# A change to a kernel

A Trainium2 kernel in raw Bass. Each change is traced through the code before it is run; then its result is given, and at the end why.

## The inputs

From the reference program:

~~~python
kernel_name = 'mk_cond_resid_d2_seqx_r4_108ae1'
~~~

The reference program's inputs, by name, type and shape:

~~~text
x: float32 [8, 256, 1024]
condB_coeff: float32 [8]
itok_B_6_15: int32 [8]
mask_Bx4096x4096_ik1: int32 [8, 1024, 1024]
L0_cond_W: float32 [1024, 1024]
L0_cond_b: float32 [1024]
L1_cond_base_weight: float32 [1024, 1024]
L1_cond_base_bias: float32 [1024]
L1_cond_lora_A_w: float32 [32, 16, 1024]
L1_cond_lora_B_w: float32 [32, 1024, 16]
~~~

## The kernel

This version passes the check below. Parts that the changes do not touch are left out, as marked.

~~~python
from contextlib import ExitStack
import concourse.bass as bass
from concourse import mybir
F32 = mybir.dt.float32
F32R = mybir.dt.float32r
I32 = mybir.dt.int32
ALU = mybir.AluOpType
ACT = mybir.ActivationFunctionType
P = 128
Q = 32
HALF = 512
def two_layer_kernel(nc, x, coeff, ids, mask, W0, b0, W1, b1, lora_a, lora_b, out):
    NB, S, D = x.shape
    NL, R, _ = lora_a.shape
    KT = D // P
    TG = HALF // P
    ST = S // P
    NS = NB * KT
    MS = 4
    WS = 3
    W0S = 3
    W1S = 3
    assert (NB, S, D, R) == (8, 256, 1024, 16) and NB * R == P
    Z0, L1B, HB, TB = 0, 4, 6, (5, 7)
# ... lines 25 to 34 left out
    WR = R + D + R
    EDGES = (0, 352, 696, D + R)
    ZB = ((0, 2, 3), (1, 6, 7))
    number = {u[:3]: n for n, u in enumerate(units)}
    def w1_place(c):
        return c if c < 3 else (c - 3) % 2
    def w1_last(c):
        return c - 3 if c < 5 else c - 2
    def copied(u):
        return sum(v[0] == "w0" for v in units[:u + 1])
    def parted(u):
        return sum(v[0] in ("w1", "a", "b") for v in units[:u + 1])
    def x_split(b, g):
        return 4 + 2 * (b - 1) + 2 - g
    def first_split(st, g):
        return 2 * st + g + 1
    def first_lo_split(st, g):
        return 2 * g + st + 1
    def l1_bank(n):
        if n < KT:
            return TB[0] if n == 0 else L1B
        return L1B + n % 2
    def z_cut(b, j):
        g = j if b % 2 == 0 else 2 - j
        lo, hi = EDGES[g], EDGES[g + 1]
        if b % 2 == 0:
            skip = R if j == 0 else 0
            return slice(lo, hi), slice(skip, hi - lo), slice(lo + skip - R, hi - R), slice(0, R)
        end = hi - R if j == 0 else hi
        return slice(R + lo, R + hi), slice(0, end - lo), slice(lo, end), slice(hi - lo - R, hi - lo)
    def sums_before(b):
        return 4 + 6 * (b - 1) if b else 0
    def moves_before(b):
        return 2 + 3 * (b - 1) if b else 0
    def stores_before(b):
        return 2 + 3 * (b - 1) if b else 0
    LAST = ((0, 0), (1, 0), (0, 1), (0, 2), (1, 1), (1, 2))
    HELD = ((1, 1), (1, 2))
    def sum_at(b, t):
        return LAST[t] if b == NB - 1 else divmod(t, 3)
    def h_hi_before(b):
        return 3 + 2 * (b - 1) if b else 0
    with ExitStack() as ctx:
        def sb(name, shape, dt=F32):
            return ctx.enter_context(nc.sbuf_tensor(name, shape, dt))
        def sem(name):
            return ctx.enter_context(nc.semaphore(name))
# ... lines 82 to 84 left out
        whi = sb("whi", [P, WS, KT, P], F32R)
        wlo = sb("wlo", [P, WS, KT, P], F32R)
        wm = sb("wm", [P, MS, D])
        xraw_at = nc.sbuf_base
        xraw = sb("xraw", [P, S // Q, S])
        xrows = nc.alloc_sbuf_tensor_at("xrows", [P, ST, D], F32, offset=xraw_at)
        xt_at = nc.sbuf_base
        xt = sb("xt", [P, TG, S])
        zeros = nc.alloc_sbuf_tensor_at("zeros", [P, HALF], F32R, offset=xt_at)
        xhl_at = nc.sbuf_base
        xhl = sb("xhl", [P, 2, KT, 2 * S], F32R)
        w0raw = nc.alloc_sbuf_tensor_at("w0raw", [P, W0S, D], F32, offset=xhl_at + KT * 2 * S * 4)
        bsort = nc.alloc_sbuf_tensor_at("bsort", [P, KT, P], F32, offset=xhl_at + KT * 2 * S * 4 + W0S * D * 4)
        yhl = sb("yhl", [P, 2, 2 * S], F32R)
        ysum_at = nc.sbuf_base
        ysum = sb("ysum", [P, 2, S])
        b0row = nc.alloc_sbuf_tensor_at("b0row", [KT, P], F32, offset=ysum_at)
        zst_at = nc.sbuf_base
        zst = sb("zst", [P, ST, D])
        w1raw = [nc.alloc_sbuf_tensor_at(f"w1raw{s}", [P, KT, P], F32, offset=zst_at + s * 4096 if s < 2 else xt_at) for s in range(W1S)]
        braw_at = nc.sbuf_base
        braw = sb("braw", [P, D])
        h_rows = nc.alloc_sbuf_tensor_at("h_rows", [Q, ST, P], F32, offset=braw_at)
        bt_at = nc.sbuf_base
        bt = sb("bt", [P, D], F32R)
        araw = nc.alloc_sbuf_tensor_at("araw", [P, D], F32, offset=bt_at)
        ht = sb("ht", [P, S], F32R)
        at = sb("at", [P, KT, 2 * P], F32R)
# ... lines 113 to 117 left out
        ident = sb("ident", [P, P])
        b0col = sb("b0col", [P, KT])
# ... lines 120 to 124 left out
        ps = ctx.enter_context(nc.psum_tensor("ps", [P, 8, HALF], F32))
# ... lines 126 to 146 left out
        b0_turned = sem("b0_turned")
        b0_moved = sem("b0_moved")
# ... lines 149 to 156 left out
        x_hi = sem("x_hi")
        x_lo = sem("x_lo")
        first_made = sem("first_made")
        first_hi = sem("first_hi")
        first_lo = sem("first_lo")
        w_made = sem("w_made")
        w_hi = sem("w_hi")
        w_lo = sem("w_lo")
        l1_done = sem("l1_done")
        y_half = sem("y_half")
        y_made = sem("y_made")
        y_hi = sem("y_hi")
        y_lo = sem("y_lo")
        l2_done = sem("l2_done")
# ... lines 171 to 180 left out
        def part_views(u, part):
            kind, c, h, bank = units[u]
            src = ps[:, bank, :]
            if kind == "w1":
                return (w1hi, w1lo)[part][:, c, R + h * HALF:R + (h + 1) * HALF], src
            if kind == "a":
                dst = at[:, 4 * h:4 * h + 4, :].rearrange("p k (b two r) -> p k b two r", b=NB, two=2)
                return dst[:, :, :, part, :], src.rearrange("p (k b r) -> p k b r", k=4, b=NB)
            dst = bhl[:, part, :].rearrange("p (m o) -> p o m", o=KT)[:, 4 * h:4 * h + 4, :]
            return dst, src.rearrange("p (o m) -> p o m", o=4)
        @block.sync
        def _(sp):
            def load_mask(n):
                b, c = divmod(n, KT)
                s = n % MS
                if n >= MS:
                    sp.wait_ge(w_lo, n - MS + 1)
                src = mask[b].rearrange("(p k) o -> p k o", k=KT)[:, :, c * P:(c + 1) * P]
                dst = wm[:, s, :].bitcast(I32).rearrange("p (k o) -> p k o", k=KT)
                sp.dma_start(dst, src).then_inc(mask_in[s], 16)
            def load_x(b):
                if b == 1:
                    sp.wait_ge(unit_turned, number["x", 1, 1] + 1)
                else:
                    sp.wait_ge(x_turned, 2 * (b - 1))
                for r in range(S // Q):
                    src = x[b, r * Q:(r + 1) * Q, :].rearrange("q (a f) -> a q f", f=S)
                    sp.dma_start(xraw[:, r, :], src).then_inc(x_in, 16)
            def load_rows(st):
                sp.dma_start(xrows[:, st, :], x[0, st * P:(st + 1) * P, :]).then_inc(rows_in[st], 16)
            def load_b0():
                sp.dma_start(b0row[:, :], b0.rearrange("(c p) -> c p", p=P)).then_inc(b0_in, 16)
            def load_b1():
                sp.dma_start(b1raw[:, :], b1.rearrange("(e o) -> e o", e=1)).then_inc(b1_in, 16)
            def load_w0(c):
                s = c % W0S
                if c >= W0S:
                    sp.wait_ge(unit_turned, number["w0", c - W0S, 1] + 1)
                sp.dma_start(w0raw[:, s, :], W0[c * P:(c + 1) * P, :]).then_inc(w0_in[c], 16)
            def load_w1(c):
                if c == 2:
                    sp.wait_ge(unit_turned, number["w0", 1, 0] + 1)
                elif c > 2:
                    sp.wait_ge(unit_turned, number["w1", w1_last(c), 1] + 1)
                src = W1.rearrange("(m p) k -> p m k", p=P)[:, :, c * P:(c + 1) * P]
                sp.dma_start(w1raw[w1_place(c)][:, :, :], src).then_inc(w1_in[c], 16)
            def read_names(adapters):
                return [sp.value_load(id_row[0:1, e:e + 1], min_val=0, max_val=NL - 1) for e in adapters]
            def load_a(adapters):
                for e in adapters:
                    src = lora_a[bass.ds(names[e], 1)].rearrange("e r d -> (e r) d")
                    sp.dma_start(araw[e * R:(e + 1) * R, :], src).then_inc(a_in, 16)
            def load_b(adapters):
                for e in adapters:
                    src = lora_b[bass.ds(names[e], 1)].rearrange("e (p o) r -> (e p) (o r)", p=P)
                    sp.dma_start(braw[:, e * P:(e + 1) * P], src).then_inc(b_in, 16)
            def move_bias():
                sp.wait_ge(consts_set, 3)
                sp.wait_ge(bias_hi, 1)
                sp.dma_start(bt[80:81, :].bitcast(F32), b1hi[:, :].bitcast(F32)).then_inc(bias_moved, 16)
                sp.wait_ge(bias_lo, 1)
                sp.dma_start(bt[81:82, :].bitcast(F32), b1lo[:, :].bitcast(F32)).then_inc(bias_moved, 16)
            def load_bt(b):
                if b == 0:
                    sp.wait_ge(parts_lo, parted(number["b", 0, 1]))
                else:
                    sp.wait_ge(z_done, sums_before(b))
                rows = slice(b * R, (b + 1) * R)
                for r in range(0, 80, R):
                    sp.dma_start(bt[r:r + R, :].bitcast(F32), bhl[rows, 0, :].bitcast(F32)).then_inc(bt_in, 16)
                sp.dma_start(bt[96:96 + R, :].bitcast(F32), bhl[rows, 1, :].bitcast(F32)).then_inc(bt_in, 16)
            def store_z(b, q):
                st = q // 2 if b == 0 else q // 3
                if q % 2 == 0:
                    sp.wait_ge(z_moved_act, moves_before(b) + q // 2 + 1)
                else:
                    sp.wait_ge(z_moved_dve, moves_before(b) + q // 2 + 1)
                cols = slice(q % 2 * HALF, (q % 2 + 1) * HALF) if b == 0 else z_cut(b, q % 3)[2]
                sp.dma_start(out[b, st * P:(st + 1) * P, cols], zst[:, st, cols]).then_inc(z_stored[st], 16)
            def store_last(t):
                st, j = LAST[t]
                if t % 2 == 0 or t == 3:
                    sp.wait_ge(z_moved_act, moves_before(NB - 1) + (1 if t == 0 else 2))
                if t % 2 == 1:
                    sp.wait_ge(z_moved_dve, moves_before(NB - 1) + t // 2 + 1)
                cols = z_cut(NB - 1, j)[2]
                if t == 3:
                    other = z_cut(NB - 1, LAST[2][1])[2]
                    cols = slice(min(cols.start, other.start), max(cols.stop, other.stop))
                sp.dma_start(out[NB - 1, st * P:(st + 1) * P, cols], zst[:, st, cols]).then_inc(z_stored[st], 16)
# ... lines 271 to 326 left out
        def _(pool):
            def eye_w0(c):
                s = c % W0S
                pool.wait_ge(w0_in[c], 16)
                diag = w0raw[:, s, c * P:(c + 1) * P]
                nc.gpsimd.tensor_tensor(diag, diag, ident[:, :], ALU.add).then_inc(w0_eyed, 1)
            def eye_w1(c):
                pool.wait_ge(w1_in[c], 16)
                diag = w1raw[w1_place(c)][:, c, :]
                nc.gpsimd.tensor_tensor(diag, diag, ident[:, :], ALU.add).then_inc(w1_eyed, 1)
            def bias_parts():
                pool.wait_ge(b1_in, 16)
                nc.gpsimd.tensor_copy(b1hi[:, :], b1raw[:, :]).then_inc(bias_hi, 1)
                pool.wait_ge(bias_hi, 1)
                nc.gpsimd.tensor_tensor(b1lo[:, :], b1raw[:, :], b1hi[:, :].bitcast(F32), ALU.subtract).then_inc(bias_lo, 1)
            def clear_bt():
                pool.wait_ge(unit_turned, number["a", 0, 1] + 1)
                nc.gpsimd.memset(bt[:, :].bitcast(F32), 0.0).then_inc(consts_set, 1)
            def sort_b():
                pool.wait_ge(b_in, 16 * NB)
                nc.gpsimd.tensor_copy(bsort[:, :, :].rearrange("p o (b r) -> p o b r", b=NB),
                                      braw[:, :].rearrange("p (b o r) -> p o b r", b=NB, o=KT)).then_inc(b_sorted, 1)
            def place_a(b):
                if b == 1:
                    pool.wait_ge(parts_lo, parted(number["a", 0, 1]))
                elif b >= 3:
                    pool.wait_ge(l2_done, KT * (b - 1))
                slot = 0 if b % 2 == 0 else R + D
                for part, row in enumerate((w1hi, w1lo)):
                    nc.gpsimd.tensor_copy(row[:, :, slot:slot + R],
                                          at[:, :, (2 * b + part) * R:(2 * b + part + 1) * R].bitcast(F32)).then_inc(a_placed, 1)
            nc.gpsimd.memset(zeros[:, :].bitcast(F32), 0.0).then_inc(consts_set, 1)
            nc.gpsimd.memset(ht[:, :].bitcast(F32), 1.0).then_inc(consts_set, 1)
            nc.gpsimd.memset(ident[:, :], 0.0).then_inc(ident_set, 1)
            pool.wait_ge(ident_set, 1)
            nc.gpsimd.affine_select(out=ident[:, :], in_=ident[:, :], compare_op=ALU.not_equal, fill=1.0, base=0,
# ... lines 363 to 390 left out
        def _(act):
            def copy_w0(c, h):
                u = number["w0", c, h]
                act.wait_ge(unit_turned, u + 1)
                nc.scalar.activation(w0t[:, c, 4 * h:4 * h + 4, :],
                                     ps[:, units[u][3], :].rearrange("p (t o) -> p t o", t=TG),
                                     ACT.Copy).then_inc(w0_copied, 1)
            def split_hi(kind, c, h):
                u = number[kind, c, h]
                act.wait_ge(unit_turned, u + 1)
                if kind == "b":
                    act.wait_ge(bias_moved, 32)
                dst, src = part_views(u, 0)
                nc.scalar.activation(dst, src, ACT.Copy).then_inc(parts_hi, 1)
            def chunk_hi(n):
                act.wait_ge(w_made, n + 1)
                if n >= WS:
                    act.wait_ge(l1_done, n - WS + 1)
                b = n // KT
                nc.scalar.activation(whi[:, n % WS, :, :], wm[:, n % MS, :].rearrange("p (k o) -> p k o", k=KT),
                                     ACT.Identity, bias=cs_minus[:, b:b + 1]).then_inc(w_hi, 1)
            def half_chunk_hi(n, g):
                if g == 0:
                    act.wait_ge(first_made, n + 1)
                else:
                    act.wait_ge(w_made, n + 1)
                k = slice(g * TG, (g + 1) * TG)
                op = nc.scalar.activation(whi[:, n, k, :], wm[:, n, g * HALF:(g + 1) * HALF].rearrange("p (k o) -> p k o", k=TG),
                                          ACT.Identity, bias=cs_minus[:, 0:1])
                if g == 0:
                    op.then_inc(first_hi, 1)
                else:
                    op.then_inc(w_hi, 1)
            def rows_hi(b, g):
                act.wait_ge(x_turned, 2 * (b - 1) + 2 - g)
                if b == 1 and g == 1:
                    act.wait_ge(unit_turned, max(number["w0", 5, 1], number["b", 0, 1]) + 1)
                elif b == 1:
                    act.wait_ge(unit_turned, number["w0", KT - 1, 1] + 1)
                if b >= 2:
                    act.wait_ge(l1_done, KT * (b - 1))
                nc.scalar.activation(xhl[:, b % 2, g * TG:(g + 1) * TG, 0:S], xt[:, :, :], ACT.Copy).then_inc(x_hi, 1)
            def first_rows_hi(st, g):
                u = number["x", st, g]
                act.wait_ge(unit_turned, u + 1)
                nc.scalar.activation(xhl[:, 0, g * TG:(g + 1) * TG, st * P:(st + 1) * P],
                                     ps[:, units[u][3], :].rearrange("p (k m) -> p k m", k=TG),
                                     ACT.Copy).then_inc(x_hi, 1)
            def half_y(n):
                act.wait_ge(l1_done, n + 1)
                if n == 0:
                    act.wait_ge(b0_moved, 1)
                if n >= 2:
                    act.wait_ge(y_lo, n - 1)
                nc.scalar.activation(ysum[:, n % 2, :], ps[:, l1_bank(n), S:2 * S], ACT.Identity,
                                     bias=b0col[:, n % KT:n % KT + 1]).then_inc(y_half, 1)
            def y_parts_hi(n):
                act.wait_ge(y_made, n + 1)
                if n >= 2:
                    act.wait_ge(l2_done, n - 1)
                nc.scalar.activation(yhl[:, n % 2, 0:S], ysum[:, n % 2, :], ACT.Copy).then_inc(y_hi, 1)
            def first_h_parts_hi():
                act.wait_ge(h_done, 1)
                act.wait_ge(consts_set, 2)
                nc.scalar.activation(ht[0:2 * R, :], ps[0:2 * R, HB, 0:S], ACT.Copy).then_inc(h_hi, 1)
                nc.scalar.activation(ht[64:64 + R, :], ps[0:R, HB, S:2 * S], ACT.Copy).then_inc(h_hi, 1)
                act.wait_ge(h_hi, 1)
                nc.scalar.activation(ht[96:96 + R, :], ht[0:R, :].bitcast(F32), ACT.Copy).then_inc(h_hi, 1)
            def h_parts_hi(b):
                act.wait_ge(h_turned, b)
                act.wait_ge(h_cleared, 1)
                act.wait_ge(z_done, sums_before(b))
                nc.scalar.activation(ht[0:R, :], h_rows[0:R, :, :].rearrange("r t m -> r (t m)"), ACT.Copy).then_inc(h_hi, 1)
                act.wait_ge(h_hi, h_hi_before(b) + 1)
                nc.scalar.activation(ht[96:96 + R, :], ht[0:R, :].bitcast(F32), ACT.Copy).then_inc(h_hi, 1)
            def first_move_z(st):
                act.wait_ge(z_done, 2 * st + 1)
                nc.scalar.activation(zst[:, st, 0:HALF], ps[:, Z0 + 2 * st, :], ACT.Copy).then_inc(z_moved_act, 1)
            def move_z(b, t):
                st, j = sum_at(b, t)
                act.wait_ge(z_done, sums_before(b) + t + 1)
                act.wait_ge(z_stored[st], 16 * stores_before(b))
                _, cut, cols, _ = z_cut(b, j)
                nc.scalar.activation(zst[:, st, cols], ps[:, ZB[st][j], cut], ACT.Copy).then_inc(z_moved_act, 1)
# ... lines 475 to 480 left out
            first_rows_hi(0, 0)
            half_chunk_hi(0, 1)
            first_rows_hi(0, 1)
            first_rows_hi(1, 0)
            first_rows_hi(1, 1)
            copy_w0(1, 0)
            copy_w0(1, 1)
            half_chunk_hi(1, 0)
            half_chunk_hi(1, 1)
            half_y(0)
            y_parts_hi(0)
            split_hi("w1", 0, 0)
            split_hi("w1", 0, 1)
            for n in range(1, KT):
                if n + 1 < KT:
                    copy_w0(n + 1, 0)
                    copy_w0(n + 1, 1)
                if n == 3:
                    y_parts_hi(2)
                half_y(n)
                if n in (4, 5):
                    split_hi("b", 0, n - 4)
                chunk_hi(n + 1)
                if n != 2:
                    y_parts_hi(n)
                split_hi("w1", n, 0)
                split_hi("w1", n, 1)
                if n == 2:
                    split_hi("a", 0, 0)
                    split_hi("a", 0, 1)
                if n in (5, 6):
                    rows_hi(1, 6 - n)
            for n in range(KT, NS):
                b, c = divmod(n, KT)
# ... lines 515 to 540 left out
        def _(dve):
            def split_lo(kind, c, h):
                u = number[kind, c, h]
                dve.wait_ge(parts_hi, parted(u))
                hi, src = part_views(u, 0)
                lo, _ = part_views(u, 1)
                nc.vector.tensor_tensor(lo, src, hi.bitcast(F32), ALU.subtract).then_inc(parts_lo, 1)
            def turn_rows(b, g):
                dve.wait_ge(x_in, 128 * b)
                dve.wait_ge(x_lo, x_split(b, g) - 1)
                if b == 1:
                    dve.wait_ge(unit_turned, number["w1", 2, 1] + 1)
                nc.vector.transpose(xt[:, :, :].rearrange("p t (n q) -> p n t q", q=Q),
                                    xraw[:, :, :].rearrange("p n (i k) -> p n k i", k=KT)[:, :, g * TG:(g + 1) * TG, :]).then_inc(x_turned, 1)
            def rows_lo(b, g):
                dve.wait_ge(x_hi, x_split(b, g))
                k = slice(g * TG, (g + 1) * TG)
                nc.vector.tensor_tensor(xhl[:, b % 2, k, S:2 * S], xt[:, :, :], xhl[:, b % 2, k, 0:S].bitcast(F32),
                                        ALU.subtract).then_inc(x_lo, 1)
            def first_rows_lo(st, g):
                u = number["x", st, g]
                dve.wait_ge(x_hi, first_split(st, g))
                k = slice(g * TG, (g + 1) * TG)
                nc.vector.tensor_tensor(xhl[:, 0, k, S + st * P:S + (st + 1) * P],
                                        ps[:, units[u][3], :].rearrange("p (k m) -> p k m", k=TG),
                                        xhl[:, 0, k, st * P:(st + 1) * P].bitcast(F32), ALU.subtract).then_inc(x_lo, 1)
            def make_w(n):
                b, c = divmod(n, KT)
                dve.wait_ge(mask_in[n % MS], 16 * (n // MS + 1))
                if b == 0:
                    dve.wait_ge(w0_copied, 2 * (c + 1))
                chunk = wm[:, n % MS, :]
                nc.vector.scalar_tensor_tensor(chunk, chunk.bitcast(I32), cs_twice[:, b:b + 1], w0t[:, c, :, :].rearrange("p k o -> p (k o)"),
                                               ALU.mult, ALU.add).then_inc(w_made, 1)
            def chunk_lo(n):
                dve.wait_ge(w_hi, n + 1)
                s = n % WS
                b = n // KT
                nc.vector.scalar_tensor_tensor(wlo[:, s, :, :], wm[:, n % MS, :].rearrange("p (k o) -> p k o", k=KT),
                                               cs_minus[:, b:b + 1], whi[:, s, :, :].bitcast(F32),
                                               ALU.add, ALU.subtract).then_inc(w_lo, 1)
            def half_make_w(n, g):
                dve.wait_ge(mask_in[n], 16)
                dve.wait_ge(w0_copied, 2 * n + g + 1)
                half = wm[:, n, g * HALF:(g + 1) * HALF]
                op = nc.vector.scalar_tensor_tensor(half, half.bitcast(I32), cs_twice[:, 0:1],
                                                    w0t[:, n, g * TG:(g + 1) * TG, :].rearrange("p k o -> p (k o)"), ALU.mult, ALU.add)
                if g == 0:
                    op.then_inc(first_made, 1)
                else:
                    op.then_inc(w_made, 1)
            def half_chunk_lo(n, g):
                if g == 0:
                    dve.wait_ge(first_hi, n + 1)
                else:
                    dve.wait_ge(w_hi, n + 1)
                k = slice(g * TG, (g + 1) * TG)
                op = nc.vector.scalar_tensor_tensor(wlo[:, n, k, :], wm[:, n, g * HALF:(g + 1) * HALF].rearrange("p (k o) -> p k o", k=TG),
                                                    cs_minus[:, 0:1], whi[:, n, k, :].bitcast(F32), ALU.add, ALU.subtract)
                if g == 0:
                    op.then_inc(first_lo, 1)
                else:
                    op.then_inc(w_lo, 1)
            def move_b0():
                dve.wait_ge(b0_turned, 1)
                nc.vector.tensor_copy(b0col[:, :], ps[:, L1B, 0:KT]).then_inc(b0_moved, 1)
            def make_y(n):
                dve.wait_ge(y_half, n + 1)
                row = ysum[:, n % 2, :]
                nc.vector.tensor_tensor(row, ps[:, l1_bank(n), 0:S], row, ALU.add).then_inc(y_made, 1)
            def y_parts_lo(n):
                dve.wait_ge(y_hi, n + 1)
                nc.vector.tensor_tensor(yhl[:, n % 2, S:2 * S], ysum[:, n % 2, :], yhl[:, n % 2, 0:S].bitcast(F32),
                                        ALU.subtract).then_inc(y_lo, 1)
            def first_h_parts_lo():
                dve.wait_ge(h_hi, 2)
                nc.vector.tensor_tensor(ht[32:32 + 2 * R, :], ps[0:2 * R, HB, 0:S], ht[0:2 * R, :].bitcast(F32),
                                        ALU.subtract).then_inc(h_lo, 1)
            def turn_h(b):
                dve.wait_ge(h_done, b + 1)
                if b >= 2:
                    dve.wait_ge(h_hi, h_hi_before(b))
                first = z_cut(b, 0)[3].start
                for a in range(P // Q):
                    op = nc.vector.transpose(h_rows[:, :, a * Q:(a + 1) * Q],
                                             ps[a * Q:(a + 1) * Q, ZB[0][0]:ZB[1][0] + 1, first:first + Q])
                op.then_inc(h_turned, 1)
            def h_parts_lo(b):
                dve.wait_ge(h_hi, h_hi_before(b) + 1)
                nc.vector.tensor_tensor(ht[32:32 + R, :], h_rows[0:R, :, :].rearrange("r t m -> r (t m)"), ht[0:R, :].bitcast(F32),
                                        ALU.subtract).then_inc(h_lo, 1)
            def first_move_z(st):
                dve.wait_ge(z_done, 2 * st + 2)
                nc.vector.tensor_copy(zst[:, st, HALF:], ps[:, Z0 + 2 * st + 1, :]).then_inc(z_moved_dve, 1)
            def move_z(b, t):
                st, j = sum_at(b, t)
                dve.wait_ge(z_done, sums_before(b) + t + 1)
                dve.wait_ge(z_stored[st], 16 * stores_before(b))
                _, cut, cols, _ = z_cut(b, j)
                nc.vector.tensor_copy(zst[:, st, cols], ps[:, ZB[st][j], cut]).then_inc(z_moved_dve, 1)
            dve.wait_ge(coeff_in, 16)
            dve.wait_ge(consts_set, 2)
            nc.vector.tensor_scalar(cs_rows[:, :], ht[0:NB, 0:P].bitcast(F32), cs_col[:, 0:1], None, ALU.mult).then_inc(coeff_spread, 1)
            dve.wait_ge(coeff_turned, 1)
            nc.vector.tensor_scalar(cs_twice[:, :], ps[:, L1B, 0:NB], 2.0, None, ALU.mult).then_inc(coeff_made, 1)
            nc.vector.tensor_scalar(cs_minus[:, :], ps[:, L1B, 0:NB], -1.0, None, ALU.mult).then_inc(coeff_made, 1)
            dve.wait_ge(coeff_made, 2)
            half_make_w(0, 0)
            half_make_w(0, 1)
            half_chunk_lo(0, 0)
            first_rows_lo(0, 0)
            half_chunk_lo(0, 1)
            first_rows_lo(1, 0)
            first_rows_lo(0, 1)
            first_rows_lo(1, 1)
            half_make_w(1, 0)
            half_make_w(1, 1)
            half_chunk_lo(1, 0)
            half_chunk_lo(1, 1)
            move_b0()
            make_y(0)
            y_parts_lo(0)
            split_lo("w1", 0, 0)
            split_lo("w1", 0, 1)
            for n in range(1, KT):
                make_w(n + 1)
                if n == 3:
                    y_parts_lo(2)
                if n == KT - 1:
                    rows_lo(1, 0)
                make_y(n)
                if n in (4, 5):
                    split_lo("b", 0, n - 4)
                chunk_lo(n + 1)
                if n != 2:
                    y_parts_lo(n)
                split_lo("w1", n, 0)
                if n == KT - 1:
                    make_w(KT + 1)
                split_lo("w1", n, 1)
                if n == 2:
                    split_lo("a", 0, 0)
                    split_lo("a", 0, 1)
                if n == 5:
                    rows_lo(1, 1)
# ... lines 686 to 713 left out
            h_parts_lo(NB - 1)
            for q in (1, 3, 5):
                move_z(NB - 1, q)
        @block.tensor
        def _(pe):
            def turn_unit(kind, c, h):
                u = number[kind, c, h]
                bank = units[u][3]
                before = [v for v in range(u) if units[v][3] == bank]
                if u == number["w0", 2, 0]:
                    pe.wait_ge(y_made, 1)
                if before and units[before[-1]][0] == "x":
                    pe.wait_ge(x_lo, first_lo_split(*units[before[-1]][1:3]))
                elif before and units[before[-1]][0] == "w0":
                    pe.wait_ge(w0_copied, copied(before[-1]))
                elif before:
                    pe.wait_ge(parts_lo, parted(before[-1]))
                if kind == "w0":
                    pe.wait_ge(w0_eyed, c + 1)
                    raw = w0raw[:, c % W0S, :].rearrange("p (j k) -> p k j", k=KT)
                    cut = [raw[:, 4 * h + m, :] for m in range(4)]
                elif kind == "w1":
                    pe.wait_ge(w1_eyed, c + 1)
                    cut = [w1raw[w1_place(c)][:, 4 * h + m, :] for m in range(4)]
                elif kind == "x":
                    pe.wait_ge(rows_in[c], 16)
                    raw = xrows[:, c, :].rearrange("p (j k) -> p k j", k=KT)
                    cut = [raw[:, 4 * h + m, :] for m in range(4)]
                elif kind == "a":
                    pe.wait_ge(a_in, 16 * NB)
                    cut = [araw[:, (4 * h + m) * P:(4 * h + m + 1) * P] for m in range(4)]
                else:
                    pe.wait_ge(b_sorted, 1)
                    cut = [bsort[:, 4 * h + m, :] for m in range(4)]
                for m in range(4):
                    op = nc.tensor.transpose(ps[:, bank, m * P:(m + 1) * P], cut[m], ident[:, :])
                op.then_inc(unit_turned, 1)
            def layer1(n, ks):
                b, c = divmod(n, KT)
                bank = l1_bank(n)
                s = n % WS
                if ks[0] == 0:
                    if n < 2:
                        pe.wait_ge(first_lo, n + 1)
                    else:
                        pe.wait_ge(w_lo, n + 1)
                    if n == 1:
                        pe.wait_ge(b0_moved, 1)
                    elif 0 < n <= KT:
                        pe.wait_ge(y_made, n)
                    elif n > KT:
                        pe.wait_ge(y_made, n - 1)
                    if n == KT + 1:
                        pe.wait_ge(parts_lo, parted(number["w1", KT - 1, 0]))
                    if c == 0 and b > 0:
                        pe.wait_ge(x_lo, x_split(b, 0))
                for k in ks:
                    if n < 2 and k == TG:
                        pe.wait_ge(w_lo, n + 1)
                    if n == 0 and k % TG == 0:
                        pe.wait_ge(x_lo, first_lo_split(ST - 1, k // TG))
                    nc.tensor.matmul(ps[:, bank, :], whi[:, s, k, :], xhl[:, b % 2, k, :],
                                     start=(k == 0), stop=False, skip_group_check=True)
                    op = nc.tensor.matmul(ps[:, bank, 0:S], wlo[:, s, k, :], xhl[:, b % 2, k, 0:S],
                                          start=False, stop=(k == KT - 1), skip_group_check=True)
                if ks[-1] == KT - 1:
                    op.then_inc(l1_done, 1)
            def first_layer1(ks, low):
                if ks[0] == 0 and not low:
                    pe.wait_ge(first_lo, 1)
                for k in ks:
                    if k == TG and not low:
                        pe.wait_ge(w_lo, 1)
                    if k % TG == 0 and low:
                        pe.wait_ge(x_lo, first_lo_split(ST - 1, k // TG))
                    elif k % TG == 0:
                        pe.wait_ge(x_hi, first_split(ST - 1, k // TG))
                    if low:
                        op = nc.tensor.matmul(ps[:, l1_bank(0), S:], whi[:, 0, k, :], xhl[:, 0, k, S:],
                                              start=(k == 0), stop=(k == KT - 1), skip_group_check=True)
                    else:
                        nc.tensor.matmul(ps[:, l1_bank(0), 0:S], whi[:, 0, k, :], xhl[:, 0, k, 0:S],
                                         start=(k == 0), stop=False, skip_group_check=True)
                        nc.tensor.matmul(ps[:, l1_bank(0), 0:S], wlo[:, 0, k, :], xhl[:, 0, k, 0:S],
                                         start=False, stop=(k == KT - 1), skip_group_check=True)
                if low and ks[-1] == KT - 1:
                    op.then_inc(l1_done, 1)
            def adapter_h(n):
                b, c = divmod(n, KT)
                if n == 0:
                    pe.wait_ge(parts_lo, parted(number["a", 0, 1]))
                pe.wait_ge(y_lo, n + 1)
                op = nc.tensor.matmul(ps[:, HB, :], at[:, c, b * 2 * R:b * 2 * R + P], yhl[:, n % 2, :],
                                      start=(c == 0), stop=(c == KT - 1))
                if n < 2:
                    op.then_inc(l2_done, 1)
                if c == KT - 1:
                    op.then_inc(h_done, 1)
            def first_layer2(c, st, oh):
                j = 2 * st + oh
                if j == 0:
                    pe.wait_ge(parts_lo, parted(number["w1", c, 1]))
                    pe.wait_ge(y_lo, c + 1)
                hi = yhl[:, c % 2, st * P:(st + 1) * P]
                lo = yhl[:, c % 2, S + st * P:S + (st + 1) * P]
                cols = slice(R + oh * HALF, R + (oh + 1) * HALF)
                nc.tensor.matmul(ps[:, Z0 + j, :], hi, w1hi[:, c, cols], start=(c == 0), stop=False)
                nc.tensor.matmul(ps[:, Z0 + j, :], hi, w1lo[:, c, cols], start=False, stop=False)
                op = nc.tensor.matmul(ps[:, Z0 + j, :], lo, w1hi[:, c, cols], start=False, stop=False)
                if j == 3 and c > 1:
                    op.then_inc(l2_done, 1)
            def layer2(n, st, j):
                b, c = divmod(n, KT)
                q = 3 * st + j
                if c == 0 and q == 0:
# ... lines 829 to 843 left out
                if q == 5:
                    op.then_inc(l2_done, 1)
                if c == KT - 1 and q == 3:
                    op.then_inc(h_done, 1)
            def first_finish(st, oh):
                if st == 0 and oh == 0:
                    pe.wait_ge(h_hi, 3)
                    pe.wait_ge(h_lo, 1)
                    pe.wait_ge(bt_in, 96)
                    pe.wait_ge(bias_moved, 32)
                nc.tensor.matmul(ps[:, Z0 + 2 * st + oh, :], ht[:, st * P:(st + 1) * P],
                                 bt[:, oh * HALF:(oh + 1) * HALF], start=False, stop=True).then_inc(z_done, 1)
            def finish(b, st, j):
                if st == 0 and j == 0:
                    pe.wait_ge(h_hi, h_hi_before(b + 1))
                    pe.wait_ge(h_lo, b + 1)
                    pe.wait_ge(bt_in, 96 * (b + 1))
                _, cut, cols, _ = z_cut(b, j)
                nc.tensor.matmul(ps[:, ZB[st][j], cut], ht[:, st * P:(st + 1) * P], bt[:, cols],
                                 start=False, stop=True, skip_group_check=True).then_inc(z_done, 1)
            def turn_b0():
                pe.wait_ge(b0_in, 16)
                pe.wait_ge(coeff_made, 2)
                nc.tensor.transpose(ps[:, L1B, 0:KT], b0row[:, :], ident[0:KT, 0:KT]).then_inc(b0_turned, 1)
            def idle_products(count):
                for _ in range(count):
                    nc.tensor.matmul(ps[:, TB[0], :], zeros[:, 0:P], zeros[:, :], start=True, stop=True)
            pe.wait_ge(consts_set, 1)
            idle_products(5)
            pe.wait_ge(ident_set, 2)
            turn_unit("w0", 0, 0)
            turn_unit("w0", 0, 1)
            pe.wait_ge(coeff_spread, 1)
            nc.tensor.transpose(ps[:, L1B, 0:NB], cs_rows[:, :], ident[0:NB, 0:NB]).then_inc(coeff_turned, 1)
            idle_products(2)
            turn_unit("x", 0, 0)
            turn_unit("x", 0, 1)
            turn_unit("x", 1, 0)
            turn_unit("x", 1, 1)
            turn_b0()
            idle_products(3)
            turn_unit("w0", 1, 0)
            turn_unit("w0", 1, 1)
            first_layer1(range(0, 4), False)
            first_layer1(range(4, 8), False)
            first_layer1(range(0, 4), True)
            first_layer1(range(4, 8), True)
            for n in range(1, KT + 1):
                if n == 1:
                    layer1(n, range(0, 2))
                    turn_unit("w1", 0, 0)
                    turn_unit("w1", 0, 1)
                    layer1(n, range(2, 4))
                    turn_unit("w0", n + 1, 0)
                    layer1(n, range(4, 6))
                    turn_unit("w0", n + 1, 1)
                    layer1(n, range(6, 8))
                elif n + 1 < KT:
                    layer1(n, range(0, 2))
                    turn_unit("w0", n + 1, 0)
                    layer1(n, range(2, 4))
                    turn_unit("w0", n + 1, 1)
                    if n == 3:
                        adapter_h(0)
                        adapter_h(1)
                    layer1(n, range(4, 6))
                    layer1(n, range(6, 8))
                else:
                    for k in range(0, KT, 2):
                        layer1(n, range(k, k + 2))
                m = n - 1
                if n in (4, 5):
                    turn_unit("b", 0, n - 4)
                if m >= 2:
                    adapter_h(m)
                first_layer2(m, 0, 0)
                if n < KT:
                    turn_unit("w1", n, 0)
                first_layer2(m, 0, 1)
# ... lines 923 to 935 left out
            for n in range(KT + 1, NS):
                b, c = divmod(n, KT)
                m = n - 1
                if c == 0:
                    layer1(n, range(0, 4))
                    pe.wait_ge(y_lo, m + 1)
                    layer2(m, 0, 0)
                    layer2(m, 1, 0)
# ... lines 944 to 951 left out
                else:
                    layer1(n, range(0, 8))
                    pe.wait_ge(y_lo, m + 1)
                    for st in range(ST):
                        for j in range(3):
                            if n < NS - 1 or (st, j) not in HELD:
                                layer2(m, st, j)
            pe.wait_ge(y_lo, NS)
            layer2(NS - 1, 0, 0)
            layer2(NS - 1, 1, 0)
# ... lines 962 to 970 left out
_INS = ["x", "condB_coeff", "itok_B_6_15", "mask_Bx4096x4096_ik1", "L0_cond_W", "L0_cond_b",
        "L1_cond_base_weight", "L1_cond_base_bias", "L1_cond_lora_A_w", "L1_cond_lora_B_w"]
_OUTS = [((8, 256, 1024), "float32")]
def kernel(**inputs):
# ... lines 975 to 980 left out
    for name in _INS:
        a = _np.ascontiguousarray(inputs[name])
        arrays[f"in_{name}_dram"] = a
        args.append(nc.dram_tensor(f"in_{name}_dram", a.shape, _mybir.dt.from_np(a.dtype), kind="ExternalInput").ap())
    for i, (shape, dtype) in enumerate(_OUTS):
        dt = _mybir.dt.from_np(_np.dtype(dtype))
        args.append(nc.dram_tensor(f"out_{i}_dram", shape, dt, kind="ExternalOutput").ap())
# ... lines 988 to 992 left out
~~~

## The check

Each version is built for the chip and then run in the instruction-level simulator with its race detector on. The run must end, and the outputs must be finite and agree with the reference within bounds. A version can fail by a data race, a semaphore race, a deadlock, NaN or inf, wrong values, a read of memory that it has not written, or a refusal by the build. The simulator fills memory that was never written with NaN and refuses most reads of bytes that still belong to an earlier tile.

## Change 1, to the kernel above

~~~diff
--- before.py
+++ after.py
@@ -50,6 +50,8 @@
         return 2 * st + g + 1
     def first_lo_split(st, g):
         return 2 * g + st + 1
+    def y_slot(n):
+        return n % 3 if n < KT else n % 2
     def l1_bank(n):
         if n < KT:
             return TB[0] if n == 0 else L1B
@@ -95,9 +97,9 @@
         xhl = sb("xhl", [P, 2, KT, 2 * S], F32R)
         w0raw = nc.alloc_sbuf_tensor_at("w0raw", [P, W0S, D], F32, offset=xhl_at + KT * 2 * S * 4)
         bsort = nc.alloc_sbuf_tensor_at("bsort", [P, KT, P], F32, offset=xhl_at + KT * 2 * S * 4 + W0S * D * 4)
-        yhl = sb("yhl", [P, 2, 2 * S], F32R)
-        ysum_at = nc.sbuf_base
-        ysum = sb("ysum", [P, 2, S])
+        ysum_at = nc.sbuf_base + 2 * 2 * S * 4
+        yhl = sb("yhl", [P, 3, 2 * S], F32R)
+        ysum = nc.alloc_sbuf_tensor_at("ysum", [P, 2, S], F32, offset=ysum_at)
         b0row = nc.alloc_sbuf_tensor_at("b0row", [KT, P], F32, offset=ysum_at)
         zst_at = nc.sbuf_base
         zst = sb("zst", [P, ST, D])
@@ -436,18 +438,24 @@
                 nc.scalar.activation(xhl[:, 0, g * TG:(g + 1) * TG, st * P:(st + 1) * P],
                                      ps[:, units[u][3], :].rearrange("p (k m) -> p k m", k=TG),
                                      ACT.Copy).then_inc(x_hi, 1)
-            def half_y(n):
+            def first_y_hi(n):
                 act.wait_ge(l1_done, n + 1)
                 if n == 0:
                     act.wait_ge(b0_moved, 1)
-                if n >= 2:
-                    act.wait_ge(y_lo, n - 1)
+                if n >= 3:
+                    act.wait_ge(l2_done, n - 2)
+                nc.scalar.activation(yhl[:, n % 3, 0:S], ps[:, l1_bank(n), 0:S], ACT.Identity,
+                                     bias=b0col[:, n:n + 1]).then_inc(y_hi, 1)
+            def half_y(n):
+                act.wait_ge(l1_done, n + 1)
+                if n == KT:
+                    act.wait_ge(l2_done, KT - 2)
+                act.wait_ge(y_lo, n - 1)
                 nc.scalar.activation(ysum[:, n % 2, :], ps[:, l1_bank(n), S:2 * S], ACT.Identity,
                                      bias=b0col[:, n % KT:n % KT + 1]).then_inc(y_half, 1)
             def y_parts_hi(n):
-                act.wait_ge(y_made, n + 1)
-                if n >= 2:
-                    act.wait_ge(l2_done, n - 1)
+                act.wait_ge(y_made, n - KT + 1)
+                act.wait_ge(l2_done, n - 1)
                 nc.scalar.activation(yhl[:, n % 2, 0:S], ysum[:, n % 2, :], ACT.Copy).then_inc(y_hi, 1)
             def first_h_parts_hi():
                 act.wait_ge(h_done, 1)
@@ -487,22 +495,17 @@
             copy_w0(1, 1)
             half_chunk_hi(1, 0)
             half_chunk_hi(1, 1)
-            half_y(0)
-            y_parts_hi(0)
+            first_y_hi(0)
             split_hi("w1", 0, 0)
             split_hi("w1", 0, 1)
             for n in range(1, KT):
                 if n + 1 < KT:
                     copy_w0(n + 1, 0)
                     copy_w0(n + 1, 1)
-                if n == 3:
-                    y_parts_hi(2)
-                half_y(n)
                 if n in (4, 5):
                     split_hi("b", 0, n - 4)
                 chunk_hi(n + 1)
-                if n != 2:
-                    y_parts_hi(n)
+                first_y_hi(n)
                 split_hi("w1", n, 0)
                 split_hi("w1", n, 1)
                 if n == 2:
@@ -604,8 +607,12 @@
             def move_b0():
                 dve.wait_ge(b0_turned, 1)
                 nc.vector.tensor_copy(b0col[:, :], ps[:, L1B, 0:KT]).then_inc(b0_moved, 1)
+            def first_y_lo(n):
+                dve.wait_ge(y_hi, n + 1)
+                nc.vector.scalar_tensor_tensor(yhl[:, n % 3, S:2 * S], ps[:, l1_bank(n), 0:S], b0col[:, n:n + 1],
+                                               yhl[:, n % 3, 0:S].bitcast(F32), ALU.add, ALU.subtract).then_inc(y_lo, 1)
             def make_y(n):
-                dve.wait_ge(y_half, n + 1)
+                dve.wait_ge(y_half, n - KT + 1)
                 row = ysum[:, n % 2, :]
                 nc.vector.tensor_tensor(row, ps[:, l1_bank(n), 0:S], row, ALU.add).then_inc(y_made, 1)
             def y_parts_lo(n):
@@ -658,22 +665,17 @@
             half_chunk_lo(1, 0)
             half_chunk_lo(1, 1)
             move_b0()
-            make_y(0)
-            y_parts_lo(0)
+            first_y_lo(0)
             split_lo("w1", 0, 0)
             split_lo("w1", 0, 1)
             for n in range(1, KT):
                 make_w(n + 1)
-                if n == 3:
-                    y_parts_lo(2)
                 if n == KT - 1:
                     rows_lo(1, 0)
-                make_y(n)
                 if n in (4, 5):
                     split_lo("b", 0, n - 4)
                 chunk_lo(n + 1)
-                if n != 2:
-                    y_parts_lo(n)
+                first_y_lo(n)
                 split_lo("w1", n, 0)
                 if n == KT - 1:
                     make_w(KT + 1)
@@ -721,7 +723,7 @@
                 bank = units[u][3]
                 before = [v for v in range(u) if units[v][3] == bank]
                 if u == number["w0", 2, 0]:
-                    pe.wait_ge(y_made, 1)
+                    pe.wait_ge(y_lo, 1)
                 if before and units[before[-1]][0] == "x":
                     pe.wait_ge(x_lo, first_lo_split(*units[before[-1]][1:3]))
                 elif before and units[before[-1]][0] == "w0":
@@ -748,62 +750,62 @@
                 for m in range(4):
                     op = nc.tensor.transpose(ps[:, bank, m * P:(m + 1) * P], cut[m], ident[:, :])
                 op.then_inc(unit_turned, 1)
-            def layer1(n, ks):
-                b, c = divmod(n, KT)
-                bank = l1_bank(n)
+            def first_layer1(n, ks, low=None):
                 s = n % WS
-                if ks[0] == 0:
+                if ks[0] == 0 and not low:
                     if n < 2:
                         pe.wait_ge(first_lo, n + 1)
                     else:
                         pe.wait_ge(w_lo, n + 1)
                     if n == 1:
                         pe.wait_ge(b0_moved, 1)
-                    elif 0 < n <= KT:
-                        pe.wait_ge(y_made, n)
-                    elif n > KT:
-                        pe.wait_ge(y_made, n - 1)
-                    if n == KT + 1:
+                    elif n > 1:
+                        pe.wait_ge(y_lo, n)
+                for k in ks:
+                    if n < 2 and k == TG and not low:
+                        pe.wait_ge(w_lo, n + 1)
+                    if n == 0 and k % TG == 0 and low:
+                        pe.wait_ge(x_lo, first_lo_split(ST - 1, k // TG))
+                    elif n == 0 and k % TG == 0:
+                        pe.wait_ge(x_hi, first_split(ST - 1, k // TG))
+                    if not low:
+                        nc.tensor.matmul(ps[:, l1_bank(n), 0:S], whi[:, s, k, :], xhl[:, 0, k, 0:S],
+                                         start=(k == 0), stop=False, skip_group_check=True)
+                    if low is not False:
+                        op = nc.tensor.matmul(ps[:, l1_bank(n), 0:S], whi[:, s, k, :], xhl[:, 0, k, S:],
+                                              start=False, stop=(low is True and k == KT - 1), skip_group_check=True)
+                    if not low:
+                        op = nc.tensor.matmul(ps[:, l1_bank(n), 0:S], wlo[:, s, k, :], xhl[:, 0, k, 0:S],
+                                              start=False, stop=(low is None and k == KT - 1), skip_group_check=True)
+                if ks[-1] == KT - 1 and low is not False:
+                    op.then_inc(l1_done, 1)
+            def layer1(n, ks):
+                b, c = divmod(n, KT)
+                bank = l1_bank(n)
+                s = n % WS
+                if ks[0] == 0:
+                    pe.wait_ge(w_lo, n + 1)
+                    if n == KT:
+                        pe.wait_ge(y_lo, KT)
+                    elif n == KT + 1:
                         pe.wait_ge(parts_lo, parted(number["w1", KT - 1, 0]))
-                    if c == 0 and b > 0:
+                    else:
+                        pe.wait_ge(y_made, n - 1 - KT)
+                    if c == 0:
                         pe.wait_ge(x_lo, x_split(b, 0))
                 for k in ks:
-                    if n < 2 and k == TG:
-                        pe.wait_ge(w_lo, n + 1)
-                    if n == 0 and k % TG == 0:
-                        pe.wait_ge(x_lo, first_lo_split(ST - 1, k // TG))
                     nc.tensor.matmul(ps[:, bank, :], whi[:, s, k, :], xhl[:, b % 2, k, :],
                                      start=(k == 0), stop=False, skip_group_check=True)
                     op = nc.tensor.matmul(ps[:, bank, 0:S], wlo[:, s, k, :], xhl[:, b % 2, k, 0:S],
                                           start=False, stop=(k == KT - 1), skip_group_check=True)
                 if ks[-1] == KT - 1:
                     op.then_inc(l1_done, 1)
-            def first_layer1(ks, low):
-                if ks[0] == 0 and not low:
-                    pe.wait_ge(first_lo, 1)
-                for k in ks:
-                    if k == TG and not low:
-                        pe.wait_ge(w_lo, 1)
-                    if k % TG == 0 and low:
-                        pe.wait_ge(x_lo, first_lo_split(ST - 1, k // TG))
-                    elif k % TG == 0:
-                        pe.wait_ge(x_hi, first_split(ST - 1, k // TG))
-                    if low:
-                        op = nc.tensor.matmul(ps[:, l1_bank(0), S:], whi[:, 0, k, :], xhl[:, 0, k, S:],
-                                              start=(k == 0), stop=(k == KT - 1), skip_group_check=True)
-                    else:
-                        nc.tensor.matmul(ps[:, l1_bank(0), 0:S], whi[:, 0, k, :], xhl[:, 0, k, 0:S],
-                                         start=(k == 0), stop=False, skip_group_check=True)
-                        nc.tensor.matmul(ps[:, l1_bank(0), 0:S], wlo[:, 0, k, :], xhl[:, 0, k, 0:S],
-                                         start=False, stop=(k == KT - 1), skip_group_check=True)
-                if low and ks[-1] == KT - 1:
-                    op.then_inc(l1_done, 1)
             def adapter_h(n):
                 b, c = divmod(n, KT)
                 if n == 0:
                     pe.wait_ge(parts_lo, parted(number["a", 0, 1]))
                 pe.wait_ge(y_lo, n + 1)
-                op = nc.tensor.matmul(ps[:, HB, :], at[:, c, b * 2 * R:b * 2 * R + P], yhl[:, n % 2, :],
+                op = nc.tensor.matmul(ps[:, HB, :], at[:, c, b * 2 * R:b * 2 * R + P], yhl[:, y_slot(n), :],
                                       start=(c == 0), stop=(c == KT - 1))
                 if n < 2:
                     op.then_inc(l2_done, 1)
@@ -814,8 +816,8 @@
                 if j == 0:
                     pe.wait_ge(parts_lo, parted(number["w1", c, 1]))
                     pe.wait_ge(y_lo, c + 1)
-                hi = yhl[:, c % 2, st * P:(st + 1) * P]
-                lo = yhl[:, c % 2, S + st * P:S + (st + 1) * P]
+                hi = yhl[:, y_slot(c), st * P:(st + 1) * P]
+                lo = yhl[:, y_slot(c), S + st * P:S + (st + 1) * P]
                 cols = slice(R + oh * HALF, R + (oh + 1) * HALF)
                 nc.tensor.matmul(ps[:, Z0 + j, :], hi, w1hi[:, c, cols], start=(c == 0), stop=False)
                 nc.tensor.matmul(ps[:, Z0 + j, :], hi, w1lo[:, c, cols], start=False, stop=False)
@@ -884,33 +886,36 @@
             idle_products(3)
             turn_unit("w0", 1, 0)
             turn_unit("w0", 1, 1)
-            first_layer1(range(0, 4), False)
-            first_layer1(range(4, 8), False)
-            first_layer1(range(0, 4), True)
-            first_layer1(range(4, 8), True)
+            first_layer1(0, range(0, 4), False)
+            first_layer1(0, range(4, 8), False)
+            first_layer1(0, range(0, 4), True)
+            first_layer1(0, range(4, 8), True)
             for n in range(1, KT + 1):
                 if n == 1:
-                    layer1(n, range(0, 2))
+                    first_layer1(n, range(0, 2))
                     turn_unit("w1", 0, 0)
                     turn_unit("w1", 0, 1)
-                    layer1(n, range(2, 4))
+                    first_layer1(n, range(2, 4))
                     turn_unit("w0", n + 1, 0)
-                    layer1(n, range(4, 6))
+                    first_layer1(n, range(4, 6))
                     turn_unit("w0", n + 1, 1)
-                    layer1(n, range(6, 8))
+                    first_layer1(n, range(6, 8))
                 elif n + 1 < KT:
-                    layer1(n, range(0, 2))
+                    first_layer1(n, range(0, 2))
                     turn_unit("w0", n + 1, 0)
-                    layer1(n, range(2, 4))
+                    first_layer1(n, range(2, 4))
                     turn_unit("w0", n + 1, 1)
                     if n == 3:
                         adapter_h(0)
                         adapter_h(1)
-                    layer1(n, range(4, 6))
-                    layer1(n, range(6, 8))
+                    first_layer1(n, range(4, 6))
+                    first_layer1(n, range(6, 8))
                 else:
                     for k in range(0, KT, 2):
-                        layer1(n, range(k, k + 2))
+                        if n < KT:
+                            first_layer1(n, range(k, k + 2))
+                        else:
+                            layer1(n, range(k, k + 2))
                 m = n - 1
                 if n in (4, 5):
                     turn_unit("b", 0, n - 4)
~~~

### Trace

1. Hunks in order.
 - `y_slot(n)`: `n % 3` below KT=8, else `n % 2`.
 - SBUF: `yhl` grows to 3 slots; `ysum` and `b0row` sit at old base + 4096.
 - ACT: new `first_y_hi`; `half_y` and `y_parts_hi` get new waits on `l2_done`, `y_lo`, `y_made`.
 - ACT program: block 0 uses `first_y_hi(n)` after `chunk_hi(n + 1)`.
 - DVE: new `first_y_lo`; `make_y` waits on `n - KT + 1`; block 0 program uses `first_y_lo`.
 - PE: `turn_unit` w0,2,0 waits `y_lo` 1; `first_layer1` serves n=0..7, output columns 0:S only; `layer1` serves n>=8; adapter and first layer-2 products use `y_slot`.

2. Space and overlap. Three slots of 512 F32R take 3*2048 = 6144 bytes; the old pair took 4096 + 2048 = 6144. Slot 2 is bytes 4096..6143, and `ysum` (2*256*4 = 2048) lies exactly on it, with `b0row` on its first 512 bytes. `zst` starts where it did. The aliasing must now be ordered by semaphores.

3. Does `b0row` survive until its read? `turn_b0` runs on PE before `first_layer1(0, ...)`. Slot 2 is first written by `first_y_hi(2)`, behind `l1_done` 3, an increment on a later PE matmul. The Trainium skill says PE matmuls complete in program order, and the transpose is one. The load was waited through `b0_in`. Ordered.

4. Slot reuse in block 0. `first_y_hi(n)` for n>=3 waits `l2_done, n - 2`. Increments: `adapter_h(0)` gives 1, `adapter_h(1)` 2, then `first_layer2(c, ..)` with j==3 gives 3 for c=2 up to 8 for c=7.
 n=3, slot 0: value 1, and `first_layer2(0)` ran at PE trip 1, before `adapter_h(0)` in trip 3. n=4: value 2, y 1 fully read. n=5, slot 2: value 3, c=2 done with `adapter_h(2)` ahead of it. n=7, slot 1: value 5, c=4 done. The lo half is written only after `y_hi, n + 1`, so the same wait covers it.

5. Is the hand-over at n=8 safe when modulus 3 becomes modulus 2? `y_parts_hi(8)` writes slot 0; the last holder is y 6 (6%3=0), freed at `l2_done` 7 = n-1. `y_parts_hi(9)` writes slot 1; last holder y 7, freed at 8 = n-1. `half_y(8)` writes `ysum`, on slot 2, whose last holder is y 5, freed at `l2_done` 6 = `KT - 2`. `half_y(9)` follows it on ACT, with that wait already taken. `half_y(10)` waits `y_lo` 9, so `y_parts_lo(8)` has read `ysum` slot 0. The residues line up.

6. Counters. `y_half` and `y_made` now start at n=8: `make_y(8)` waits `y_half` 1, `y_parts_hi(8)` waits `y_made` 1. `layer1(10)` waits `y_made, n - 1 - KT` = 1, namely `make_y(8)`, which read bank 4; `layer1(11)` waits 2, the reader of bank 5. `y_hi` and `y_lo` still count every n, so `y_parts_lo(8)` on 9 is right. Each is incremented by one engine in order.

7. PSUM banks. n=0 uses bank 5, n=1..7 bank 4. `first_layer1(n)` for n>1 waits `y_lo, n`: `first_y_lo(n-1)` has read bank 4, and it followed `first_y_hi(n-1)` through `y_hi`, so ACT and DVE do not meet in the bank. n=1 keeps `b0_moved`. `layer1(8)` waits `y_lo` 8. `layer1(9)` on bank 5 loses its `y_made` 8 wait; its remaining wait is `parts_lo` for w1,7,0, and the y 0 read in bank 5 closed at `y_lo` 1 before w0,2,0. The `units` bank table is left out, but its assignment is unaltered, and the new wait comes later than the old one.

8. Accumulation. For n=0, `low=False` runs whi*xhi with start at k=0 and wlo*xhi over k=0..7; `low=True` then adds whi*xlo with `start=False` into 0:S, stopping at k=7. No bank 5 write comes between. For n=1..7, `low is None` issues all three per k, with start only on the first and stop only on the last wlo product. `l1_done` goes on the final op in both forms. Every term appears once; the S: half is no longer needed or read for n<8, while `layer1` and `half_y` keep it for n>=8.

9. Operand readiness at n=0: `x_hi` 3 and 4 for g=0,1; ACT order (0,0),(0,1),(1,0),(1,1) gives them. Low: `x_lo` 2 and 4; DVE order (0,0),(1,0),(0,1),(1,1) matches. `w_lo` at k=4 remains for n<2. For n=1 the low x halves were waited for earlier on PE.

10. New operands. `first_y_lo` takes one PSUM tensor, a [P,1] SBUF scalar and one SBUF tensor, starting at partition 0, and writes SBUF: legal. It computes (psum + b0) - hi; the ACT form with scale 1 makes the same fp32 sum before rounding to F32R. Does DVE read `b0col` right after its own `move_b0` unguarded? No: `y_hi` 1 comes from `first_y_hi(0)`, which waited `b0_moved` 1, so the read is ordered.

11. Deadlock trips. Trip 1: PE w0,2,0 needs `y_lo` 1, which needs `l1_done` 1 and `b0_moved`; both precede it. ACT then copies w0,2, `chunk_hi(2)`, `first_y_hi(1)` on `l1_done` 2. Trip 3: `l1_done` 4 lies past `adapter_h(0)`, which needs the a parts made in ACT and DVE trip 2, after `first_y_hi(2)`, itself needing only `l1_done` 3. Trip 4: `split_hi("b")` precedes `first_y_hi(4)`; PE turns b after its trip-4 products and before needing `y_lo` 5. Trip 7: `rows_lo(1, 0)` needs `x_hi` 6 from ACT trip 6; `layer1(8)` then gets `x_lo` 6, `w_lo` 9, `y_lo` 8. No cycle appears.

12. Left out: part of `layer2`, the `units` table, and later program lines. The printed `layer2` callers use n>=8, where `y_slot` equals `n % 2`. An unseen wait on `y_made` with the old count would hang, but no printed line suggests one.

13. Weighing. No fault was found. The riskiest access is `half_y(8)` writing `ysum` over slot 2, closed by `act.wait_ge(l2_done, KT - 2)`; next is the slot change in `y_parts_hi(8)`, closed by `l2_done, n - 1`. The forecast is a pass.

Verdict before the run: it passes the check (chance of passing: 90 in 100).

### Result

The version passed the check.

## Why change 1 passed

A near version failed with a data race:

~~~text
PsumBankConflict: PSUM bank conflict (core 0): DVE READ(ps) and the earlier PE WRITE(ps) both use PSUM bank 4, partitions 0-31, and nothing orders them: the earlier instruction is PE instruction #68 and engine DVE is only synchronized with PE instructions through #44.
Prior Instruction I-2286 :  PE Matmult out=[dt.float32@ps_set+2048:[[4096, 128], [1, 256]]] in=[dt.float32r@xhl_set+3840:[[8192, 128], [1, 256]], dt.float32r@whi_set+896:[[3072, 128], [1, 128]]] start_tensor_calc=False stop_tensor_calc=True tile_size=(128, 128) tile_position=(0, 0)  update:S[l1_done]++1
[cut]
~~~

From that version to this one (the hunks that bear on the fault; 9 others are left out):

~~~diff
--- before.py
+++ after.py
@@ -51,7 +51,9 @@
     def first_lo_split(st, g):
         return 2 * g + st + 1
-    def first_sums(n):
-        return slice(n % 2 * S, n % 2 * S + S)
+    def y_slot(n):
+        return n % 3 if n < KT else n % 2
     def l1_bank(n):
+        if n < KT:
+            return TB[0] if n == 0 else L1B
         return L1B + n % 2
     def z_cut(b, j):
@@ -607,9 +607,9 @@
             def move_b0():
                 dve.wait_ge(b0_turned, 1)
-                nc.vector.tensor_copy(b0col[:, :], ps[:, L1B, S:S + KT]).then_inc(b0_moved, 1)
+                nc.vector.tensor_copy(b0col[:, :], ps[:, L1B, 0:KT]).then_inc(b0_moved, 1)
             def first_y_lo(n):
                 dve.wait_ge(y_hi, n + 1)
-                nc.vector.scalar_tensor_tensor(yhl[:, n % 2, S:2 * S], ps[:, L1B, first_sums(n)], b0col[:, n:n + 1],
-                                               yhl[:, n % 2, 0:S].bitcast(F32), ALU.add, ALU.subtract).then_inc(y_lo, 1)
+                nc.vector.scalar_tensor_tensor(yhl[:, n % 3, S:2 * S], ps[:, l1_bank(n), 0:S], b0col[:, n:n + 1],
+                                               yhl[:, n % 3, 0:S].bitcast(F32), ALU.add, ALU.subtract).then_inc(y_lo, 1)
             def make_y(n):
                 dve.wait_ge(y_half, n - KT + 1)
@@ -762,5 +761,5 @@
                         pe.wait_ge(b0_moved, 1)
                     elif n > 1:
-                        pe.wait_ge(y_lo, n - 1)
+                        pe.wait_ge(y_lo, n)
                 for k in ks:
                     if n < 2 and k == TG and not low:
@@ -771,11 +770,11 @@
                         pe.wait_ge(x_hi, first_split(ST - 1, k // TG))
                     if not low:
-                        nc.tensor.matmul(ps[:, L1B, sums], whi[:, s, k, :], xhl[:, 0, k, 0:S],
+                        nc.tensor.matmul(ps[:, l1_bank(n), 0:S], whi[:, s, k, :], xhl[:, 0, k, 0:S],
                                          start=(k == 0), stop=False, skip_group_check=True)
                     if low is not False:
-                        op = nc.tensor.matmul(ps[:, L1B, sums], whi[:, s, k, :], xhl[:, 0, k, S:],
+                        op = nc.tensor.matmul(ps[:, l1_bank(n), 0:S], whi[:, s, k, :], xhl[:, 0, k, S:],
                                               start=False, stop=(low is True and k == KT - 1), skip_group_check=True)
                     if not low:
-                        op = nc.tensor.matmul(ps[:, L1B, sums], wlo[:, s, k, :], xhl[:, 0, k, 0:S],
+                        op = nc.tensor.matmul(ps[:, l1_bank(n), 0:S], wlo[:, s, k, :], xhl[:, 0, k, 0:S],
                                               start=False, stop=(low is None and k == KT - 1), skip_group_check=True)
                 if ks[-1] == KT - 1 and low is not False:
@@ -868,5 +867,5 @@
                 pe.wait_ge(b0_in, 16)
                 pe.wait_ge(coeff_made, 2)
-                nc.tensor.transpose(ps[:, L1B, S:S + KT], b0row[:, :], ident[0:KT, 0:KT]).then_inc(b0_turned, 1)
+                nc.tensor.transpose(ps[:, L1B, 0:KT], b0row[:, :], ident[0:KT, 0:KT]).then_inc(b0_turned, 1)
             def idle_products(count):
                 for _ in range(count):
~~~

The place most easily broken is PSUM bank 4, where `turn_b0` leaves its result and `move_b0` reads it. Here `return TB[0] if n == 0 else L1B` puts the n=0 sums in bank 5. The next first-layer write to bank 4 is therefore n=1, behind `pe.wait_ge(b0_moved, 1)`; the banks of the transposes stand in the left-out `units` table.

The near version sent n=0 to `ps[:, L1B, sums]`. Its `first_layer1` waits on `b0_moved` only at n=1, so nothing ordered the n=0 products with `move_b0`. Different columns (`S:S + KT` against 0:S) did not help.

PE instructions counted from the printed program: 5+8+1+2+16+1+3+8 = 44 up to `turn_unit("w0", 1, 1)`, then 16+8 = 68. So #68 is the last n=0 product, matching `whi` offset 896 (k=7) and `l1_done`. DVE knows #44 through `w0_copied` in `half_make_w(1, 1)`. The reader is likely `move_b0`, since `first_y_lo(0)` is ordered after `l1_done` through `y_hi`. The message leaves the reader's line unnamed.

The deciding rule, from the message and the Trainium skill's PSUM page, is that two engines must be ordered per bank and quadrant, whatever the columns. By the code, the near version's `pe.wait_ge(y_lo, n - 1)` also let PE write bank 4 during reads of the previous sums. This version waits `y_lo, n`. That second conflict was not run separately.

On a chip. No chip run of this version is shown, and a pass in the simulator leaves that open.

The trace in hindsight. The forecast was right. Step 7 decided it: n=0 in bank 5, n=1..7 in bank 4, "n=1 keeps `b0_moved`", then `y_lo, n` before each reuse. It never spelled out that the bank 5 choice is what keeps `move_b0` clear of the n=0 products. Recounted as correct: 6144 bytes, `l2_done` 1 to 8, `KT - 2` = 6 for y 5, and `x_lo` 2 and 4. Steps 7 and 11 lean on the left-out `units` table and on the unprinted turning of the a units. Step 12 leaves `layer2` and later program lines open. The pass settles those doubts for the simulator only.

To carry over. When first-layer sums are moved between PSUM banks, list every small result parked in the target bank, such as the `b0` transpose, and check that its reader is waited for before the first new write. Disjoint columns of one bank do not separate two engines.
